# A change to a kernel

A Trainium2 kernel in raw Bass. Each change is traced through the code before it is run; then its result is given, and at the end why.

## The inputs

From the reference program:

~~~python
kernel_name = 'mk_macaron_d1_jaxref_r8_b83ca2'
~~~

The reference program's inputs, by name, type and shape:

~~~text
L0_attn_x: float32 [2, 1024, 256]
L0_attn_wq: float32 [256, 16, 128]
L0_attn_wk: float32 [256, 16, 128]
L0_attn_wv: float32 [256, 16, 128]
L0_attn_wo: float32 [16, 128, 256]
L0_ffn_gate_w: float32 [8, 256]
L0_ffn_w_up: float32 [704, 256]
L0_ffn_w_gate: float32 [704, 256]
L0_ffn_w_down: float32 [256, 704]
L0_ffn_up_A: float32 [8, 16, 256]
L0_ffn_up_B: float32 [8, 704, 16]
L0_ffn_gate_A: float32 [8, 16, 256]
L0_ffn_gate_B: float32 [8, 704, 16]
L0_ffn_down_A: float32 [8, 16, 704]
L0_ffn_down_B: float32 [8, 256, 16]
~~~

## The kernel

This version passes the check below. Parts that the changes do not touch are left out, as marked.

~~~python
from contextlib import ExitStack
import numpy as np
import concourse.bass as bass
from concourse import mybir
ALU = mybir.AluOpType
ACT = mybir.ActivationFunctionType
AX = mybir.AxisListType
F32 = mybir.dt.float32
F32R = mybir.dt.float32r
BF16 = mybir.dt.bfloat16
U32 = mybir.dt.uint32
I32 = mybir.dt.int32
# ... lines 13 to 20 left out
CHUNKS = TOKENS // CHUNK
CT = CHUNK // P
HEADS, HD = 16, 128
PAIRS = HEADS // 2
EXPERTS, RANK, HIDDEN = 8, 16, 704
ER = EXPERTS * RANK
FULL = HIDDEN // P
TAIL = HIDDEN - FULL * P
HT = FULL + 1
# ... lines 30 to 35 left out
OFF_A = KT * EXPERTS
BLOCK0 = OFF_A + KT * 2 * ER
BLOCK = 1152
AT_UP, AT_GATE, AT_LORA_UP, AT_LORA_GATE, AT_DOWN_A, AT_DOWN = 0, 256, 512, 640, 768, 896
TAIL_LORA_UP, TAIL_LORA_GATE, TAIL_DOWN_A, TAIL_DOWN, TAIL_DOWN_B = 256, 384, 512, 640, 896
FFN_COLS = BLOCK0 + HT * BLOCK
SPLITS = 1 + HT
EARLY_SPLITS = 4
MASK_ROWS = 4 * EXPERTS
ROUTE_CHAIN, ROUTE_MAX, ROUTE_SHIFTED, ROUTE_SUMMED = 12, 6, 7, 8
EX_M1, EX_D, EX_C1, EX_C2 = range(4)
EX_COLS = 4 * P
UM_UP, UM_UP_STEP, UM_GATE, UM_GATE_STEP = range(4)
U, G, S0, S1, D1, D2, OUT0, OUT1 = range(8)
MASK_BANK, SPREAD_BANKS = S0, [S1, S0, S1, S0]
FIRST_MASK_BANK, FIRST_SPREAD_BANKS = D1, [D2, D1, D2, D1]
LN_BANKS = [(U, G), (S0, S1), (D1, D2), (OUT0, OUT1)]
# ... lines 53 to 59 stand in the diff
T_LAG, PV_LAG, OUT_LAG = 2, 5, 8
ROPE_LAG = 2
PAIR_SPLITS_AT = {"o": 7, "v": 17, "k": 21, "q": 23}
DRAIN_STEPS = OUT_LAG + 1
EARLY_NORMS = 3
STATS_AT, STATS_STEP = [-11, -6, 6], [1, 1, 0]
NORM_AT, TURN_AT = [-1, 2, 7], [2, 3, 8]
DRAIN_SPLIT_AT, DRAIN_SPLITS = 3, EARLY_SPLITS
GROUPS_AT = [0, 1, 2, 3, 4, 6, 8, 10]
UNIT_GROUPS = 12
KINDS = ["v", "k", "q", "o"]
RAW_OF = {"k": 0, "q": 1, "v": 2, "o": 2}
def tile_groups(i):
    first = 1 - i % 2
    out = []
    while first <= i + 1 - i % 2:
        n = min(4, i + 2 - i % 2 - first)
# ... lines 77 to 79 left out
def build(nc, x_in, ffn_w, expand_w, attn_w, rope_w, out):
    with ExitStack() as ctx:
# ... lines 82 to 85 left out
        x_sb = sbuf(ctx, "x_sb", [P, TILES, D])
# ... lines 87 to 132 left out
        with ExitStack() as st:
# ... lines 134 to 136 left out
            for k in "kq":
# ... lines 138 to 147 left out
            for i in range(2):
                for kind in (q_h, q_l, k_h, k_l):
                    kind.append(sbuf(st, f"qk{i}_{len(q_h) + len(q_l) + len(k_h) + len(k_l)}", [P, SEQ], F32R))
# ... lines 151 to 211 left out
        dm_parts = sem("dm_parts")
# ... lines 213 to 215 left out
        out_done = sem("out_done")
        x_updated = sem("x_updated")
# ... lines 218 to 252 left out
        def rope_low_part(eng, index, u, k):
            eng.wait_ge(proj_high, index + 1)
            h, l = ((k_h, k_l), (q_h, q_l))[k % 2]
            cols = slice(512 * (k // 2), 512 * (k // 2) + 512)
            low(eng, l[u % 2][:, cols], rot[:, k % 2], h[u % 2][:, cols]).then_inc(proj_ready, 1)
# ... lines 258 to 283 left out
        def tile_at(p, t):
            return (p, t) if t >= 0 else (p - 1, t + STEPS)
# ... lines 286 to 290 left out
        def side_work(p, t, first, last):
            if t >= STEPS:
# ... lines 293 to 306 left out
        def misc_bank(t):
            return MISC_BANKS[t % SEQ_TILES] if t < STEPS else MISC_BANKS[-1]
        def rotation_to_end(p, t, first, last):
            if t < ROPE_LAG:
                work = None if first else side_work(p - 1, t - ROPE_LAG + STEPS, False, False)
# ... lines 312 to 314 left out
        def tile_of_step(p, t, lag, first):
            q, s = tile_at(p, t - lag)
            return None if (first and t < lag) or t - lag >= STEPS else (q, s)
# ... lines 318 to 337 left out
        def _(sp):
# ... lines 339 to 343 left out
            def load(p, kind):
                sp.dma_start(w_raw[RAW_OF[kind]][:], attn_w[p, KINDS.index(kind)]).then_inc(wa_loaded[kind], 16)
            def load_pair(p):
                for kind, last, count in (("k", "k", p), ("q", "q", p), ("v", "o", p), ("o", "v", p + 1)):
                    sp.wait_ge(wa_ready[last], count)
                    sp.nop(nofuse=True)
                    load(p, kind)
# ... lines 351 to 370 left out
            sp.wait_ge(scores_done, STEPS * PAIRS)
            load_expand()
            for c in range(CHUNKS - 1):
                sp.wait_ge(x_updated, 2 * (CHUNKS + c) + 2)
                sp.dma_start(out_view[c], chunk_tiles(c)).then_inc(stored, 16)
            for half in range(2):
                tiles = slice(CT // 2 * half, CT // 2 * half + CT // 2)
                sp.wait_ge(x_updated, 2 * (2 * CHUNKS - 1) + half + 1)
# ... lines 379 to 382 left out
        def _(pool):
# ... lines 384 to 392 left out
            def layer_norm(n, k=0):
                pool.wait_ge(ln_var, n + 1)
                pool.tensor_tensor(rstd[:, k], var_eps[:, k], minus_half[:], ALU.pow).then_inc(ln_rstd, 1)
# ... lines 396 to 415 left out
            def ffn_chunk(f, c):
                g = CHUNKS * f + c
                ahead = c < CHUNKS - 1
                for m in range(FULL):
                    if f == 0 and c > 0 and m == 2:
                        layer_norm(CHUNKS + c - 1)
                    if ahead and m == 4:
# ... lines 423 to 425 left out
                    if ahead and m == 3:
# ... lines 427 to 432 left out
            def ffn(f):
                if f == 0:
                    for c in range(CHUNKS):
                        layer_norm(c, c % 2)
                        if c == CHUNKS - 2:
                            split_ffn(f, 0)
                else:
                    layer_norm(2 * CHUNKS + EARLY_NORMS, EARLY_NORMS % 2)
# ... lines 441 to 450 left out
            def rope_sin(index, ch):
                pool.wait_ge(proj_swapped, index + 1)
                need(pool, proj_rot, index)
                pool.tensor_tensor(rot_sin[:], swapped[:], rope[:, 1, 512 * ch:512 * ch + 512], ALU.mult)\
                    .then_inc(proj_sin, 1)
            def attention(p, first, last):
                for t in range(STEPS + (DRAIN_STEPS if last else 0)):
                    q, s = tile_at(p, t - 1)
                    if s < STEPS and not (first and t == 0):
                        n = P * (s % SEQ_TILES + 1)
                        pool.wait_ge(inv_done, STEPS * q + s + 1)
                        pool.nop(nofuse=True)
                        pool.tensor_scalar(probs[s % 4][:, 0:n], probs[s % 4][:, 0:n], inv_sum[:, s % 4:s % 4 + 1], 1.0,
                                           ALU.mult, ALU.mult).then_inc(probs_ready, 1)
                    side = side_work(p, t, first, last)
                    if side and side[0] == "proj":
                        rope_sin(side[2], side[3] // 2)
                    turn = rotation_to_end(p, t, first, last)
                    if turn:
                        rope_low_part(pool, turn[2], turn[1], turn[3])
                    if last:
                        for c in range(EARLY_NORMS):
                            if t == STEPS + STATS_AT[c] + CT * STATS_STEP[c] + 1:
                                layer_norm(2 * CHUNKS + c, c % 2)
                        if 0 <= t - STEPS - DRAIN_SPLIT_AT - 1 < DRAIN_SPLITS:
# ... lines 476 to 487 stand in the diff
            attention(PAIRS - 1, False, True)
            ffn(1)
        @block.scalar
        def _(act):
            def split_ffn(f, n):
                act.wait_ge(w_loaded[n], 16 * (f + 1))
                at = block_cols(n)
                act.activation(w_h[:, at], w_in[:, at], ACT.Copy).then_inc(w_high, 1)
            def keep_logits(f, c):
                act.wait_ge(logitsT_done, 4 * f + c + 1)
                act.activation(logitsT(c), ps[0:EXPERTS, LOGIT_BANKS[c], :], ACT.Copy).then_inc(logitsT_kept, 1)
            def layer_norm_high(n, c, banks=(OUT0, OUT1)):
                for kt in range(KT):
                    act.wait_ge(xn_turned, KT * n + (kt + 1))
                    act.activation(xnT_h[:, kt, chunk_cols(c)], ps[:, banks[kt], :], ACT.Copy)\
                        .then_inc(xn_high, 1)
            def mask_high_part(g, bank):
# ... lines 505 to 522 left out
            def silu(g, m, j):
                rows, bank = (P, U) if m < FULL else (TAIL, G)
# ... lines 525 to 528 left out
            def hid_high_part(g, m, j):
                rows = P if m < FULL else TAIL
# ... lines 531 to 534 left out
            def mixed_high_part(g, m):
                rows = P if m < FULL else TAIL
# ... lines 537 to 543 left out
            def ffn_chunk(f, c):
                g = CHUNKS * f + c
                ahead = c < CHUNKS - 1
                for m in range(HT):
                    if ahead and m == 4:
# ... lines 549 to 551 left out
                    if ahead and m == 1:
                        mask_high_part(g + 1, MASK_BANK)
                    if ahead and m == 2:
                        keep_spread(g + 1, EX_C1, SPREAD_BANKS)
                    if f == 0 and c > 0 and m == 4:
                        layer_norm_high(CHUNKS + c - 1, c - 1, (S0, S1))
                    if m < FULL:
                        silu(g, m, 1)
                        hid_high_part(g, m, 0)
                    else:
                        if f == 0 and not ahead:
                            split_pair("k", 0)
                        hid_high_part(g, m, 0)
                        if f == 0 and not ahead:
                            split_pair("q", 0)
                            act.wait_ge(mixed_used, stage(g, FULL))
                            swap_halves(0, FIRST_PROJECTIONS[0])
                        silu(g, m, 1)
                    if ahead and m == 1:
                        keep_spread(g + 1, EX_M1, SPREAD_BANKS)
                        keep_spread(g + 1, EX_D, SPREAD_BANKS)
                    if ahead and m == 2:
                        keep_spread(g + 1, EX_C2, SPREAD_BANKS)
                    if ahead and m == 3:
                        um_high_part(g + 1, UM_UP)
                        um_high_part(g + 1, UM_UP_STEP)
                    if c == 0 and EARLY_SPLITS + m < SPLITS:
                        split_ffn(f, EARLY_SPLITS + m)
                    hid_high_part(g, m, 1)
                    if c > 0 and m == 0:
                        dm_high_part(g - 1)
# ... lines 583 to 588 stand in the diff
            def ffn(f):
                if f == 0:
                    for c in range(CHUNKS):
                        layer_norm_high(c, c, LN_BANKS[c])
                        split_ffn(f, c)
                        if c > 0:
                            keep_logits(f, c - 1)
                else:
                    layer_norm_high(2 * CHUNKS + EARLY_NORMS - 1, EARLY_NORMS - 1, LN_BANKS[EARLY_NORMS - 1])
                    act.wait_ge(y_added, 8 * PAIRS)
                    for c in range(EARLY_NORMS):
                        keep_logits(f, c)
                    layer_norm_high(2 * CHUNKS + EARLY_NORMS, EARLY_NORMS, LN_BANKS[EARLY_NORMS])
                keep_logits(f, CHUNKS - 1)
                act.wait_ge(expand_loaded, 16 * (f + 1))
                act.activation(expand[:].rearrange("p a b -> p (a b)"), expand_raw[:], ACT.Copy).then_inc(expand_ready, 1)
                act.wait_ge(route_chain, ROUTE_CHAIN * f + ROUTE_SHIFTED)
# ... lines 606 to 610 left out
            def split_pair(kind, p):
                act.wait_ge(wa_loaded[kind], 16 * (p + 1))
                if kind in "kq":
                    need(act, proj_done, 16 * p - (kind == "k"))
                elif kind == "v":
                    need(act, v_done, 8 * p)
                else:
                    need(act, y_done, 8 * p)
                act.activation(wa_h[kind][:].rearrange("p a b -> p (a b)"), w_raw[RAW_OF[kind]][:], ACT.Copy)\
                    .then_inc(wa_high[kind], 1)
# ... lines 621 to 625 left out
            def rope_high(index, u, k):
                act.wait_ge(proj_rot, index + 1)
                h = (k_h, q_h)[k % 2]
                act.activation(h[u % 2][:, 512 * (k // 2):512 * (k // 2) + 512], rot[:, k % 2], ACT.Copy)\
                    .then_inc(proj_high, 1)
# ... lines 631 to 634 left out
            def attention(p, first, last):
                for t in range(STEPS + (DRAIN_STEPS if last else 0)):
# ... lines 637 to 648 left out
                    if turn:
                        rope_high(turn[2], turn[1], turn[3])
# ... lines 651 to 656 left out
                    side = side_work(p, t, first, last)
                    if side and side[0] == "v":
                        value_high(side[2], side[1], side[3], misc_bank(t))
                    if t < STEPS:
                        view, a, n = score_view(t % 2, t % SEQ_TILES)
                        act.wait_ge(max_done, STEPS * p + t + 1)
# ... lines 663 to 665 left out
                                       bias=neg_max[:, t % 4:t % 4 + 1], scale=-1.0,
                                       accum_out=row_sum[:, t % 4:t % 4 + 1]).then_inc(exp_done, 1)
                    if first and t < 2:
                        rope_high(2 + t, 0, 2 + t)
                    if first and t == 0:
                        layer_norm_high(2 * CHUNKS - 1, CHUNKS - 1)
                    if side and side[0] == "proj":
                        swap_halves(side[2], misc_bank(t))
                    for kind, at in PAIR_SPLITS_AT.items():
                        if t == at and (kind == "o" or not last):
                            split_pair(kind, p + (kind != "o"))
                    if last:
                        for c in range(EARLY_NORMS):
                            if t == STEPS + TURN_AT[c] + 1:
                                layer_norm_high(2 * CHUNKS + c, c, LN_BANKS[c])
                        if 0 <= t - STEPS - DRAIN_SPLIT_AT < DRAIN_SPLITS:
                            if t == STEPS + DRAIN_SPLIT_AT:
# ... lines 683 to 689 stand in the diff
            split_pair("v", 0)
            swap_halves(3, FIRST_PROJECTIONS[3])
            attention(0, True, False)
            for p in range(1, PAIRS - 1):
                attention(p, False, False)
            attention(PAIRS - 1, False, True)
            ffn(1)
        @block.vector
        def _(dve):
            def layer_norm_stats(n, c, k=0):
                for tt in range(CT):
                    tile_stats(c, tt, k, tt == CT - 1)
                aggregate(n, k)
            def tile_stats(c, tt, k, is_last):
                ins = dve.bn_stats(stats[:, k, tt, :], x_sb[:, ds(CT * c + tt, 1), :].rearrange("p a d -> p (a d)"))
                if is_last:
                    ins.then_inc(ln_stats, 1)
            def aggregate(n, k):
                dve.wait_ge(ln_stats, n + 1)
                dve.nop(nofuse=True)
# ... lines 710 to 714 left out
            def layer_norm(n, c, k=0, dst=xn, ahead=0, tiles=range(CT)):
                if tiles[0] == 0:
                    dve.wait_ge(ln_rstd, n + 1)
                    need(dve, xn_turned, KT * (n - ahead))
                for tt in tiles:
                    ins = dve.tensor_scalar(dst[:, tt, :], x_sb[:, ds(CT * c + tt, 1), :].rearrange("p a d -> p (a d)"),
                                            mean_var[:, k, tt, 0:1], rstd[:, k, tt:tt + 1], ALU.subtract, ALU.mult)
                if tiles[-1] == CT - 1:
                    ins.then_inc(xn_ready, 1)
# ... lines 724 to 781 left out
            def update_x(g, c, banks=(0, 1)):
                for k in banks:
                    dve.wait_ge(out_done, 2 * g + (k + 1))
                    tiles = x_sb[:, ds(CT * c + 2 * k, 2), :].rearrange("p a d -> p (a d)")
                    dve.scalar_tensor_tensor(out=tiles, in0=ps[:, OUT0 + k, :], scalar=0.5, in1=tiles,
                                             op0=ALU.mult, op1=ALU.add).then_inc(x_updated, 1)
# ... lines 788 to 793 left out
            def mask_low_rank(g, s):
# ... lines 795 to 797 left out
                dve.tensor_tensor(part_sum[:, s % 2], ps[:, S1 if s < UM_GATE else S0, :], spread[:, g % 2, s % 2],
                                  ALU.mult).then_inc(um_raw, 1)
            def weigh_gate(g, m, j):
# ... lines 801 to 804 left out
                if m < FULL:
                    if m > 0:
                        dve.wait_ge(hid_low, 2 * FULL * g + 2 * m - 1 + j)
                    dve.wait_ge(gate_done, 2 * FULL * g + 2 * m + j + 1)
                    dve.tensor_tensor(hid[:, j], ps[:, G, :], spread[:, g % 2, EX_C1 + j], ALU.mult)\
                        .then_inc(gate_weighed, 1)
                else:
                    dve.wait_ge(hid_low, 2 * FULL * g + 2 * m - 1 + j)
                    dve.wait_ge(up_done, 2 * x + j + 1)
                    dve.tensor_tensor(hid[0:TAIL, j], ps[TAIL:2 * TAIL, G, :], spread[TAIL:2 * TAIL, g % 2, EX_C1 + j],
                                      ALU.mult).then_inc(gate_weighed, 1)
            def hidden(g, m, j):
                rows = P if m < FULL else TAIL
# ... lines 818 to 821 left out
            def mix(g, m):
                rows = P if m < FULL else TAIL
                x = stage(g, m)
                dve.wait_ge(hid_done, 2 * x + 2)
                if m > 0:
                    dve.wait_ge(mixed_low, FULL * g + m)
# ... lines 828 to 830 left out
            def tail_hid_low(g, j):
                dve.wait_ge(hid_high, 2 * stage(g, FULL) + j + 1)
                low(dve, hid_h[TAIL:P, j], hid[0:TAIL, j], hid_h[0:TAIL, j]).then_inc(tail_low, 1)
            def tail_mixed_low(g):
                dve.wait_ge(mixed_high, stage(g, FULL) + 1)
                low(dve, mixed_h[TAIL:P], mixed[0:TAIL], mixed_h[0:TAIL]).then_inc(tail_low, 1)
            def dm_part(g, j):
                dve.wait_ge(hid_used, 2 * stage(g, FULL) + j + 1)
                if j == 0:
                    dve.tensor_tensor(part_sum[:, 0], ps[:, D1, :], spread[:, g % 2, EX_M1], ALU.mult).then_inc(dm_parts, 1)
                else:
                    dve.scalar_tensor_tensor(out=part_sum[:, 1], in0=spread[:, g % 2, EX_D], scalar=0.0, in1=ps[:, D2, :],
                                             op0=ALU.max, op1=ALU.mult).then_inc(dm_parts, 1)
            def dm_sum(g):
                dve.wait_ge(dm_parts, 2 * g + 2)
# ... lines 846 to 854 left out
            def ffn_chunk(f, c):
                g = CHUNKS * f + c
                ahead = c < CHUNKS - 1
                norm = f == 0 and c > 0
                for m in range(HT):
                    if ahead and m == 0:
                        pad_mask(g + 1, c + 1)
                    if norm and m == 2:
                        dve.wait_ge(x_updated, 2 * g)
                        dve.nop(nofuse=True)
                        layer_norm_stats(CHUNKS + c - 1, c - 1)
                    if norm and m == 3:
                        layer_norm(CHUNKS + c - 1, c - 1)
                    if norm and m == 5:
                        layer_norm_low(CHUNKS + c - 1, c - 1, (S0, S1))
                    if ahead and m == 4:
                        mask_low_rank(g + 1, UM_GATE)
                        mask_low_rank(g + 1, UM_GATE_STEP)
                    weigh_gate(g, m, 0)
                    hidden(g, m, 0)
                    if c > 0 and m == 0:
                        dm_part(g - 1, 0)
                    if ahead and m == 1:
                        mask_low_part(g + 1, MASK_BANK)
                    if c > 0 and m == 1:
                        update_x(g - 1, c - 1)
# ... lines 881 to 891 stand in the diff
                    hidden(g, m, 1)
                    if c > 0 and m == 0:
                        dm_part(g - 1, 1)
                        dm_sum(g - 1)
                    mix(g, m)
                    if c > 0 and m == 0:
                        dm_low_part(g - 1)
                    if m == FULL:
                        tail_hid_low(g, 1)
# ... lines 901 to 916 stand in the diff
                    dve.memset(cm_pad[:], 0.0)
                    for c in range(CHUNKS + 1):
                        if c < CHUNKS:
                            dve.wait_ge(x_loaded[c], 16)
                            if c == 0:
                                dve.wait_ge(consts_made, 5)
                            layer_norm_stats(c, c, c % 2)
                        if c > 0:
                            layer_norm(c - 1, c - 1, (c - 1) % 2, xn_of(c - 1, 0), min(c - 1, 1))
                        if c > 1:
                            layer_norm_low(c - 2, c - 2, LN_BANKS[c - 2])
                else:
                    dve.wait_ge(y_added, 8 * PAIRS)
                    dve.nop(nofuse=True)
                    last = 2 * CHUNKS + EARLY_NORMS
                    layer_norm_stats(last, EARLY_NORMS, EARLY_NORMS % 2)
                    dve.memset(cm_pad[:], 0.0)
                    layer_norm_low(last - 1, EARLY_NORMS - 1, LN_BANKS[EARLY_NORMS - 1])
                    layer_norm(last, EARLY_NORMS, EARLY_NORMS % 2, xn_of(EARLY_NORMS, 1), 1)
# ... lines 936 to 940 left out
            def split_pair(kind, p):
                dve.wait_ge(wa_high[kind], p + 1)
                low(dve, wa_l[kind][:].rearrange("p a b -> p (a b)"), w_raw[RAW_OF[kind]][:],
                    wa_h[kind][:].rearrange("p a b -> p (a b)")).then_inc(wa_ready[kind], 1)
            def rope_cos(index, k, bank):
                dve.wait_ge(proj_done, index + 1)
                need(dve, proj_ready, index - 1)
                dve.tensor_tensor(rot[:, k % 2], ps[:, bank, :], rope[:, 0, 512 * (k // 2):512 * (k // 2) + 512],
                                  ALU.mult).then_inc(proj_cos, 1)
            def rope_sum(index, k):
                dve.wait_ge(proj_cos, index + 1)
                dve.wait_ge(proj_sin, index + 1)
                dve.tensor_tensor(rot[:, k % 2], rot[:, k % 2], rot_sin[:], ALU.add).then_inc(proj_rot, 1)
# ... lines 954 to 957 left out
            def invert_sum(p, t, first):
                tile = tile_of_step(p, t, 1, first)
                if tile:
                    q, s = tile
                    dve.wait_ge(exp_done, STEPS * q + s + 1)
                    dve.reciprocal(inv_sum[:, s % 4:s % 4 + 1], row_sum[:, s % 4:s % 4 + 1]).then_inc(inv_done, 1)
            def norm_early(n, c, d):
                k = c % 2
                if d == STATS_AT[c]:
                    dve.wait_ge(y_added, 8 * PAIRS - (6, 4, 2)[c])
                    dve.nop(nofuse=True)
# ... lines 969 to 973 left out
                if d == NORM_AT[c]:
                    if c == 0:
                        dve.wait_ge(proj_ready, UNITS * 4 * PAIRS)
                        dve.wait_ge(scores_done, STEPS * PAIRS - SEQ_TILES)
                    elif c == 1:
                        dve.wait_ge(scores_done, STEPS * PAIRS)
                    layer_norm(n, c, k, xn_of(c, 1), min(c, 1))
                if d == TURN_AT[c] + 1:
                    layer_norm_low(n, c, LN_BANKS[c])
            def attention(p, first, last):
                for t in range(STEPS + (DRAIN_STEPS if last else 0)):
                    y = out_of_step(p, t, OUT_LAG + 1, first)
                    if y:
                        b, c, index, _ = y
                        tiles = x_sb[:, SEQ_TILES * b + 2 * c:SEQ_TILES * b + 2 * c + 2, :].rearrange("p a d -> p (a d)")
                        dve.wait_ge(y_done, index + 1)
                        need(dve, y_added, index - 3)
                        dve.tensor_tensor(tiles, ps[:, misc_bank(t - 1), :], tiles, ALU.add).then_inc(y_added, 1)
                    turn = rotation_to_end(p, t, first, last)
                    if turn:
                        rope_sum(turn[2], turn[3])
                    if t % 2 == 1:
                        invert_sum(p, t, first)
                    if t < STEPS:
                        view, a, n = score_view(t % 2, t % SEQ_TILES)
                        dve.wait_ge(scores_done, STEPS * p + t + 1)
                        dve.nop(nofuse=True)
                        dve.tensor_tensor_reduce(out=view, in0=view,
                                                 in1=causal[:, SEQ - a * n:].rearrange("p (a n) -> p a n", a=a),
# ... lines 1003 to 1009 stand in the diff
                    tile = tile_of_step(p, t, T_LAG + 1, first)
                    if tile:
                        q, s = tile
                        i = s % SEQ_TILES
                        half = P * (i % 2)
                        for n, (slot, count) in enumerate(tile_groups(i)):
                            dve.wait_ge(pT_high, groups_before(q, s) + n + 1)
                            bank = T_BANK + (GROUPS_AT[i] + n) % 2
                            low(dve, pT_l[i // 2 % 2][:, slot:slot + count, half:half + P],
                                ps[:, bank, 0:P * count].rearrange("p (a b) -> p a b", a=count),
                                pT_h[i // 2 % 2][:, slot:slot + count, half:half + P]).then_inc(pT_ready, 1)
                    side = side_work(p, t, first, last)
                    if side and side[0] == "proj":
                        rope_cos(side[2], side[3], misc_bank(t))
                    elif side:
                        value_low(side[2], side[1], side[3], misc_bank(t))
                    chunk = chunk_of_step(p, t, PV_LAG + 1, first)
                    if chunk:
                        u, c, index, _, _ = chunk
                        h, l = ((oA_h[:, 256 * c:256 * c + 256], oA_l[:, 256 * c:256 * c + 256]) if u % 2 == 0
                                else (oB_h[:, c % 2], oB_l[:, c % 2]))
                        dve.wait_ge(o_high, index + 1)
                        low(dve, l, ps[:, PV_BANK, 0:256], h).then_inc(o_ready, 1)
                    if t % 2 == 0:
                        invert_sum(p, t, first)
                    for kind, at in PAIR_SPLITS_AT.items():
                        if t == at + 1 and (kind == "o" or not last):
                            split_pair(kind, p + (kind != "o"))
                    if last:
# ... lines 1039 to 1048 stand in the diff
                attention(p, False, False)
            attention(PAIRS - 1, False, True)
            ffn(1)
        @block.tensor
        def _(pe):
            def product(dst, w, x, start, stop, skip=False):
                pe.matmul(dst, w[0], x[0], start=start, stop=False, skip_group_check=skip)
                pe.matmul(dst, w[0], x[1], start=False, stop=False, skip_group_check=skip)
                return pe.matmul(dst, w[1], x[0], start=False, stop=stop, skip_group_check=skip)
            def xnT(kt, cols):
                return xnT_h[:, kt, cols], xnT_l[:, kt, cols]
            def layer_norm(n, src=xn, banks=(OUT0, OUT1)):
                pe.wait_ge(xn_ready, n + 1)
                for kt in range(KT):
                    if banks == (OUT0, OUT1):
                        need(pe, xnT_ready, KT * n - (KT - 1) + kt)
                    for tt in range(CT):
                        ins = pe.transpose(ps[:, banks[kt], P * tt:P * tt + P], src[:, tt, P * kt:P * kt + P], ident[:])
                    ins.then_inc(xn_turned, 1)
# ... lines 1068 to 1086 left out
            def bank_free(bank):
                if bank in bank_user:
                    kind, index = bank_user[bank]
                    pe.wait_ge({"proj": proj_swapped, "v": v_ready, "o": y_added}[kind], index + 1)
                elif bank == MISC_BANKS[-1]:
                    pe.wait_ge(xnT_ready, KT * 2 * CHUNKS)
            def project(index, u, k, bank):
                kind = "kq"[k % 2]
                h, l = wa_h[kind], wa_l[kind]
                head, b, at = u % 2, u // 2, 512 * (k // 2)
                cols = slice(SEQ * b + at, SEQ * b + at + 512)
                bank_free(bank)
# ... lines 1099 to 1103 left out
            def low_rank_products(g, c, gate):
                for kt in range(KT):
                    ins = product(ps[:, (S1, S0)[gate], :], (w_a(w_h, kt, gate), w_a(w_l, kt, gate)),
# ... lines 1107 to 1129 left out
            def down_a(g, m, j):
                if m < FULL:
                    pe.wait_ge(hid_low, 2 * FULL * g + 2 * m + j + 1)
                    ins = product(ps[:, D1 + j, :], (in_block(w_h, m, AT_DOWN_A), in_block(w_l, m, AT_DOWN_A)),
                                  (hid_h[:, j], hid_l[:, j]), m == 0, False)
                else:
                    pe.wait_ge(tail_low, 3 * g + j + 1)
                    pe.matmul(ps[:, D1 + j, :], in_block(w_h, m, TAIL_DOWN_A), hid_h[:, j], start=False, stop=False)
                    ins = pe.matmul(ps[:, D1 + j, :], in_block(w_l, m, TAIL_DOWN_A), hid_h[:, j], start=False, stop=True)
                ins.then_inc(hid_used, 1)
            def down(g, m):
                if m < FULL:
                    pe.wait_ge(mixed_low, FULL * g + m + 1)
                else:
                    pe.wait_ge(tail_low, 3 * g + 3)
                for tt in range(CT):
                    tok = slice(P * tt, P * tt + P)
                    dst = ps[:, OUT0 + tt // 2, D * (tt % 2):D * (tt % 2) + D]
                    if m < FULL:
# ... lines 1149 to 1156 left out
            def down_b(g):
                pe.wait_ge(dm_low, g + 1)
                for tt in range(CT):
                    cols = slice(P * tt, P * tt + P)
                    ins = product(ps[:, OUT0 + tt // 2, D * (tt % 2):D * (tt % 2) + D], (dm_h[:, cols], dm_l[:, cols]),
                                  (in_block(w_h, FULL, TAIL_DOWN_B, D), in_block(w_l, FULL, TAIL_DOWN_B, D)),
# ... lines 1163 to 1165 left out
            def slot_a(f, c, m):
# ... lines 1167 to 1177 left out
                if f == 0 and c > 0 and m == 4:
# ... lines 1179 to 1182 left out
                    layer_norm(CHUNKS + c - 1, xn, (S0, S1))
# ... lines 1184 to 1196 left out
            def ffn_chunk(f, c):
                g = CHUNKS * f + c
                for m in range(HT):
                    x = stage(g, m)
                    if c > 0 or m > 0:
                        before = (g, m - 1) if m > 0 else (g - 1, FULL)
# ... lines 1203 to 1206 left out
                    if m < FULL:
                        if before:
                            pe.wait_ge(silu_done, 2 * x if m > 0 else 2 * x - 2)
                            base(U, m, AT_UP, c)
                        lora(U, g, m, AT_LORA_UP, UM_UP).then_inc(up_done, 1)
                        if before:
# ... lines 1213 to 1215 left out
                            base(G, m, AT_GATE, c)
                        lora(G, g, m, AT_LORA_GATE, UM_GATE).then_inc(gate_done, 1)
# ... lines 1218 to 1225 left out
                        lora(U, g, m, AT_LORA_UP, UM_UP_STEP).then_inc(up_done, 1)
# ... lines 1227 to 1229 left out
                        lora(G, g, m, AT_LORA_GATE, UM_GATE_STEP).then_inc(gate_done, 1)
                        slot_b(f, c, m)
                        if m == 1 and c > 0:
                            pe.wait_ge(x_updated, 2 * g)
                        if before:
                            down(*before)
                    else:
                        pe.wait_ge(gate_weighed, 2 * x)
                        base(G, m, AT_UP, c)
                        lora(G, g, m, TAIL_LORA_UP, UM_UP, stop=False)
                        lora(G, g, m, TAIL_LORA_GATE, UM_GATE).then_inc(up_done, 1)
# ... lines 1241 to 1250 left out
                        lora(G, g, m, TAIL_LORA_UP, UM_UP_STEP, stop=False)
                        lora(G, g, m, TAIL_LORA_GATE, UM_GATE_STEP).then_inc(up_done, 1)
                        if last and f == 1:
                            down(*before)
            def first_projection(k):
                if k < 2:
                    pe.wait_ge(wa_ready["kq"[k]], 1)
                project(k, 0, k, FIRST_PROJECTIONS[k])
            def ffn(f):
                if f == 0:
                    pe.wait_ge(consts_made, 5)
                if f == 0:
                    for c in range(CHUNKS):
                        layer_norm(c, xn_of(c, 0), LN_BANKS[c])
                        if c > 0:
                            router_logits(f, c - 1)
                else:
# ... lines 1268 to 1270 left out
                    layer_norm(2 * CHUNKS + EARLY_NORMS, xn_of(EARLY_NORMS, 1), LN_BANKS[EARLY_NORMS])
# ... lines 1272 to 1278 left out
                base(U, 0, AT_UP, 0)
                base(G, 0, AT_GATE, 0)
                turn_mask(first, FIRST_MASK_BANK)
                pe.wait_ge(expand_ready, f + 1)
                pe.wait_ge(mask_high, first + 1)
                spread_out(first, EX_M1, FIRST_SPREAD_BANKS)
                pe.wait_ge(mask_low, first + 1)
                spread_out(first, EX_D, FIRST_SPREAD_BANKS)
                spread_out(first, EX_C1, FIRST_SPREAD_BANKS)
                spread_out(first, EX_C2, FIRST_SPREAD_BANKS)
                for c in range(CHUNKS):
                    ffn_chunk(f, c)
                last = first + CHUNKS - 1
                if f == 0:
                    pe.wait_ge(xnT_ready, KT * (2 * CHUNKS - 1))
                    first_projection(1)
                    first_projection(2)
                for j in range(2):
# ... lines 1297 to 1302 stand in the diff
                bank_free(bank)
                for half in range(2):
                    tok = SEQ * b + P * (2 * k + half)
                    for kt in range(KT):
                        ins = product(ps[:, bank, 256 * half:256 * half + 256], xnT(kt, slice(tok, tok + P)),
                                      (wa_h["v"][:, kt, :], wa_l["v"][:, kt, :]), kt == 0, kt == KT - 1)
                ins.then_inc(v_done, 1)
                bank_user[bank] = "v", index
            def side(p, t, first, last):
                work = side_work(p, t, first, last)
                if not work:
                    return
                kind, what, index, k = work
                if kind == "proj":
                    if t >= STEPS - SEQ_TILES and k < 2:
                        pe.wait_ge(wa_ready["kq"[k % 2]], p + 2)
                    project(index, what, k, misc_bank(t))
                else:
                    if first and t < SEQ_TILES and k == 0:
                        pe.wait_ge(wa_ready["v"], 1)
                    if t >= STEPS - SEQ_TILES and k == 0:
                        pe.wait_ge(wa_ready["v"], p + 2)
                    values(index, what, k, misc_bank(t))
            def scores(p, t, first):
                u, i = unit_of(t)
# ... lines 1328 to 1333 stand in the diff
                    pe.wait_ge(proj_ready, 4 * (UNITS * p + u) + 2 + i // 2)
                for part_at in range(a):
                    dst = ps[:, 2 * (t % 2) + part_at, 0:n]
                    keys = slice(n * part_at, n * part_at + n)
                    rows = slice(P * i, P * i + P)
                    ins = product(dst, (q_h[u % 2][:, rows], q_l[u % 2][:, rows]),
                                  (k_h[u % 2][:, keys], k_l[u % 2][:, keys]), True, True)
                ins.then_inc(scores_done, 1)
# ... lines 1342 to 1347 stand in the diff
                    for k in range(count):
                        kt = 2 * (i // 2) + 1 - (slot + k)
                        ins = pe.transpose(ps[:, bank, P * k:P * k + P], probs[s % 4][:, P * kt:P * kt + P], ident[:])
                    ins.then_inc(turned, 1)
            def weigh(u, c, index, q, s, first_unit):
                pe.wait_ge(pT_ready, groups_through(q, s))
                need(pe, o_ready, index)
                if first_unit:
                    pe.wait_ge(v_ready, c + 1)
                elif c == 0 and u % 2 == 0:
                    pe.wait_ge(v_ready, 4 * (2 * q + u // 2) + 4)
                head, b = u % 2, u // 2
                order = [1, 0] + list(range(2, 2 * c + 2))
                for slot in order:
                    kt = 2 * c + 1 - slot
                    w = tuple(v[:, b, kt, HD * head:HD * head + HD] for v in (v_h, v_l))
                    q = slice(P if slot == 0 else 0, 2 * P)
                    ins = product(ps[:, PV_BANK, q], w, (pT_h[c % 2][:, slot, q], pT_l[c % 2][:, slot, q]),
                                  slot == order[0], slot == order[-1], skip=True)
                ins.then_inc(pv_done, 1)
            def project_out(b, c, index, q, bank):
                if c == 0 and b == 0:
                    pe.wait_ge(wa_ready["o"], q + 1)
                pe.wait_ge(o_ready, 16 * q + 8 * b + 4 + c + 1)
                bank_free(bank)
                for half in range(2):
                    at = slice(256 * c + P * half, 256 * c + P * half + P)
                    for head in range(2):
                        o = ((oA_h[:, at], oA_l[:, at]) if head == 0 else
                             tuple(v[:, c % 2, P * half:P * half + P] for v in (oB_h, oB_l)))
                        ins = product(ps[:, bank, 256 * half:256 * half + 256], o,
                                      (wa_h["o"][:, head, :], wa_l["o"][:, head, :]), head == 0, head == 1)
                ins.then_inc(y_done, 1)
                bank_user[bank] = "o", index
            def attention(p, first, last):
# ... lines 1383 to 1393 stand in the diff
                    y = out_of_step(p, t, OUT_LAG, first)
                    if y:
                        project_out(*y, misc_bank(t))
                    tile = tile_of_step(p, t, T_LAG, first)
                    if tile:
                        turn(*tile)
                    for c in range(EARLY_NORMS if last else 0):
                        if t == STEPS + TURN_AT[c]:
                            if c == 0:
                                pe.wait_ge(exp_done, STEPS * PAIRS)
                            if c == 2:
                                pe.wait_ge(pT_ready, UNITS * UNIT_GROUPS * PAIRS)
                            layer_norm(2 * CHUNKS + c, xn_of(c, 1), LN_BANKS[c])
            ffn(0)
            attention(0, True, False)
            for p in range(1, PAIRS - 1):
                attention(p, False, False)
            attention(PAIRS - 1, False, True)
            ffn(1)
def pack_ffn(gate_w, w_up, w_gate, w_down, up_A, up_B, gate_A, gate_B, down_A, down_B):
    def by_kt(a):
        return a.reshape(KT, P, -1).transpose(1, 0, 2)
    def rows(a, m):
        if m < FULL:
            return a[P * m:P * m + P]
        return np.concatenate([a[P * FULL:], a[P * FULL:]], axis=0)
# ... lines 1420 to 1426 left out
    for m in range(FULL):
        cols = slice(P * m, P * m + P)
        parts += [by_kt(up[:, cols]), by_kt(gate[:, cols]), up_b[:, cols], gate_b[:, cols], rows(down_a, m), rows(down, m)]
    cut = FULL * P
    none = np.zeros((ER, TAIL), up_b.dtype)
    parts += [by_kt(np.concatenate([up[:, cut:], gate[:, cut:]], axis=1)),
              np.concatenate([up_b[:, cut:], none], axis=1), np.concatenate([none, gate_b[:, cut:]], axis=1),
              rows(down_a, FULL), rows(down, FULL), down_B.transpose(0, 2, 1).reshape(ER, D)]
# ... lines 1435 to 1460 left out
def kernel(**inputs):
# ... lines 1462 to 1474 left out
    args = [nc.dram_tensor(n, a.shape, mybir.dt.from_np(a.dtype), kind="ExternalInput").ap() for n, a in arrays.items()]
    out = nc.dram_tensor("out", (TOKENS, D), F32, kind="ExternalOutput").ap()
# ... lines 1477 to 1479 left out
~~~

## The check

Each version is built for the chip and then run in the instruction-level simulator with its race detector on. The run must end, and the outputs must be finite and agree with the reference within bounds. A version can fail by a data race, a semaphore race, a deadlock, NaN or inf, wrong values, a read of memory that it has not written, or a refusal by the build. The simulator fills memory that was never written with NaN and refuses most reads of bytes that still belong to an earlier tile. The race detector takes semaphore waits and drains, with what follows from them, as order. Queue order serves between TensorE's matmuls and transposes, except in the row-tile case below; on another engine it does not order a compute instruction's write after an earlier compute instruction's read, whatever the distance. It also counts as data races, when nothing orders them, two engines on one PSUM bank and 32-partition quadrant, reads included; two matmuls from different row tiles of one tiling mode into one bank and quadrant; and two Pool instructions in which different Q7 cores both read or both write the same 16 partitions, the cores being counted from each operand's start partition. A wait on an engine's compute instruction covers its earlier compute instructions. Most reads of SBUF or PSUM bytes last written under another tensor's name are refused, padding included.

## Change 1, to the kernel above

~~~diff
--- before.py
+++ after.py
@@ -53,7 +53,7 @@
 LOGIT_BANKS = [U, G, D2, U]
 TURNED_BANKS = [D1, D1, D1, OUT0]
 T_BANK, PV_BANK = 4, 6
-FIRST_PROJECTIONS = [U, S0, S1, G]
+FIRST_PROJECTIONS = [U, S1, S0, D1]
 MISC_BANKS = [1, 3, 7, 3, 7, 7, 7, 7]
 UNITS = 4
 STEPS = UNITS * SEQ_TILES
@@ -476,12 +476,10 @@
                             split_ffn(1, t - STEPS - DRAIN_SPLIT_AT - 1)
             ffn(0)
             pool.wait_ge(rope_loaded, 16)
-            rope_sin(0, 0)
-            rope_low_part(pool, 0, 0, 0)
-            rope_sin(1, 0)
-            layer_norm(2 * CHUNKS - 1)
-            rope_sin(2, 1)
-            rope_sin(3, 1)
+            for k in range(4):
+                rope_sin(k, k // 2)
+                if k == 2:
+                    layer_norm(2 * CHUNKS - 1)
             attention(0, True, False)
             for p in range(1, PAIRS - 1):
                 attention(p, False, False)
@@ -583,6 +581,7 @@
                     mixed_high_part(g, m)
                 if not ahead and f == 0:
                     act.activation(table_scratch[:], minus_half[:, 0:1], ACT.Exp)
+                    rope_high(0, 0, 0)
                     swap_halves(1, FIRST_PROJECTIONS[1])
                 if not ahead:
                     dm_high_part(g)
@@ -683,7 +682,6 @@
                                 act.wait_ge(scores_done, STEPS * PAIRS)
                             split_ffn(1, t - STEPS - DRAIN_SPLIT_AT)
             ffn(0)
-            rope_high(0, 0, 0)
             rope_high(1, 0, 1)
             swap_halves(2, FIRST_PROJECTIONS[2])
             act.wait_ge(out_done, 2 * CHUNKS)
@@ -881,11 +879,12 @@
                     if ahead and m == 3:
                         mask_low_rank(g + 1, UM_UP)
                         mask_low_rank(g + 1, UM_UP_STEP)
+                    if m == FULL and f == 0 and not ahead:
+                        split_pair("k", 0)
                     if m == FULL:
                         tail_hid_low(g, 0)
                     if m == FULL and f == 0 and not ahead:
-                        for kind in "kq":
-                            split_pair(kind, 0)
+                        split_pair("q", 0)
                         dve.wait_ge(rope_loaded, 16)
                         rope_cos(0, 0, FIRST_PROJECTIONS[0])
                     weigh_gate(g, m, 1)
@@ -901,16 +900,19 @@
                         tail_mixed_low(g)
                 if not ahead:
                     if f == 0:
+                        rope_sum(0, 0)
                         rope_cos(1, 1, FIRST_PROJECTIONS[1])
                     for j in range(2):
                         dm_part(g, j)
                     dm_sum(g)
                     if f == 0:
-                        rope_sum(0, 0)
+                        rope_low_part(dve, 0, 0, 0)
                     dm_low_part(g)
                     if f == 0:
+                        rope_cos(2, 2, FIRST_PROJECTIONS[2])
                         rope_sum(1, 1)
-                        rope_cos(2, 2, FIRST_PROJECTIONS[2])
+                        rope_low_part(dve, 1, 0, 1)
+                        rope_cos(3, 3, FIRST_PROJECTIONS[3])
                     update_x(g, c)
             def ffn(f):
                 if f == 0:
@@ -1003,7 +1005,8 @@
                                                  scale=-SCALE, scalar=HUGE, op0=ALU.add, op1=ALU.min,
                                                  accum_out=neg_max[:, t % 4:t % 4 + 1]).then_inc(max_done, 1)
                     if first and t < 2:
-                        rope_sum(2 + t, 2 + t)
+                        if t == 1:
+                            rope_sum(3, 3)
                         rope_low_part(dve, 2 + t, 0, 2 + t)
                     if first and t == 0:
                         layer_norm_low(2 * CHUNKS - 1, CHUNKS - 1)
@@ -1039,10 +1042,11 @@
                         for c in range(EARLY_NORMS):
                             norm_early(2 * CHUNKS + c, c, t - STEPS)
             ffn(0)
-            rope_low_part(dve, 1, 0, 1)
-            rope_cos(3, 3, FIRST_PROJECTIONS[3])
+            split_pair("v", 0)
+            rope_sum(2, 2)
+            dve.wait_ge(x_updated, 2 * CHUNKS)
+            dve.nop(nofuse=True)
             layer_norm_stats(2 * CHUNKS - 1, CHUNKS - 1)
-            split_pair("v", 0)
             layer_norm(2 * CHUNKS - 1, CHUNKS - 1, dst=xn_last)
             attention(0, True, False)
             for p in range(1, PAIRS - 1):
@@ -1297,6 +1301,7 @@
                     down_a(last, FULL, j)
                 down(last, FULL)
                 if f == 0:
+                    pe.wait_ge(dm_parts, 2 * last + 1)
                     first_projection(3)
                 down_b(last)
             def values(index, b, k, bank):
@@ -1328,6 +1333,8 @@
                 view, a, n = score_view(t % 2, i)
                 if not (first and t < 2):
                     pe.wait_ge(exp_done, STEPS * p + t - 1)
+                elif t == 1:
+                    bank_free(FIRST_PROJECTIONS[2])
                 if i in (4, 5):
                     bank_free(2 * (t % 2) + 1)
                 if i % 4 == 0:
@@ -1342,6 +1349,8 @@
             def turn(q, s):
                 i = s % SEQ_TILES
                 pe.wait_ge(probs_ready, STEPS * q + s + 1)
+                if q == 0 and s == 0:
+                    bank_free(FIRST_PROJECTIONS[3])
                 for n, (slot, count) in enumerate(tile_groups(i)):
                     need(pe, pT_ready, groups_before(q, s) + n - 1)
                     bank = T_BANK + (GROUPS_AT[i] + n) % 2
@@ -1383,11 +1392,14 @@
                 if not first:
                     bank_user.update({1: ("proj", 16 * p), 3: ("v", 8 * p + 1), 7: ("v", 8 * p + 3)})
                 for t in range(STEPS + (DRAIN_STEPS if last else 0)):
-                    if t < STEPS:
+                    if first and t == 0:
+                        side(p, t, first, last)
                         scores(p, t, first)
-                    side(p, t, first, last)
-                    if first and t == 0:
                         layer_norm(2 * CHUNKS - 1, xn_last)
+                    else:
+                        if t < STEPS:
+                            scores(p, t, first)
+                        side(p, t, first, last)
                     chunk = chunk_of_step(p, t, PV_LAG, first)
                     if chunk:
                         weigh(*chunk, first and chunk[0] == 0)
~~~

### Trace

1. The diff, hunk by hunk.
 - `FIRST_PROJECTIONS` goes from banks [0, 2, 3, 1] to [0, 3, 2, 4] (U, S1, S0, D1).
 - Pool: `rope_low_part(pool, 0, 0, 0)` goes; the order is `rope_sin` 0, 1, 2, `layer_norm(7)`, `rope_sin` 3.
 - ACT: `rope_high(0, 0, 0)` moves before `swap_halves(1)` and `dm_high_part`; it touches rot slot 0, k_h[0] and proj_high.
 - DVE, m == FULL: split "k" moves ahead of `tail_hid_low(g, 0)`; split "q" stays after it.
 - DVE, chunk end: `rope_sum(0)` is first; `rope_low_part` 0 and 1 and `rope_cos(3)` move ahead of `update_x`.
 - DVE attention: `rope_sum(2)` leaves t = 0; `rope_sum(3)` stays at t = 1.
 - DVE after ffn(0): split "v", `rope_sum(2)`, a wait on x_updated 2*CHUNKS, then the statistics.
 - PE: a dm_parts wait before `first_projection(3)`, `bank_free` of bank 2 at scores t = 1, `bank_free` of bank 4 at turn (0, 0), and `side` before `scores` at the first t = 0.

2. Bank 3 for projection 1 and bank 2 for projection 2. Last users are the mask products and the transposes of `layer_norm(CHUNKS + c - 1, xn, (S0, S1))`, n = 6 at c = 3 (CHUNKS = 4, as LN_BANKS shows). PE waits `xnT_ready, KT * (2 * CHUNKS - 1)`, that is all low parts through n = 6. The low part follows the ACT high copy. Exchanging the two banks is covered by the same wait.

3. Bank 4 for projection 3. Is D1 still being read? `dm_part(g, 0)` reads `ps[:, D1, :]` and makes dm_parts 2g+1 = 7. The new `pe.wait_ge(dm_parts, 2 * last + 1)` waits for exactly 7, so the DVE read is complete. The second part reads D2, bank 5, and need not be waited for here. `dm_part(3, 0)` itself waits hid_used from `down_a(last, FULL, 0)`, which PE issues before this wait. No cycle.

4. DVE order at the end: `tail_mixed_low`, sum 0, cos 1, dm_part 0, dm_part 1, dm_sum, low 0, dm_low, cos 2, sum 1, low 1, cos 3, `update_x`, split v, sum 2. ACT order: `swap_halves(0)`, silu 1, hid_high 1, mixed_high, Exp, high 0, swap 1, dm_high, high 1, swap 2, out_done 8, split v, swap 3. Does a cycle close?
 - sum 0 needs proj_sin 1, from Pool after swap 0, which ACT does before silu 1. DVE's cos 0 comes earlier.
 - cos 1 needs proj_done 2; PE issues projection 1 before the tail `down_a`, with "q" split by then.
 - low 0 needs proj_high 1; ACT high 0 needs only proj_rot 1.
 - dm_low needs ACT's dm_high, behind swap 1, and swap 1 has cos 1, issued before dm_sum.
 - cos 2 needs proj_done 3 and proj_ready 1. sum 1 needs proj_sin 2: swap 1, then Pool's `need(pool, proj_rot, 1)`, met by sum 0.
 - low 1 needs high 1, after dm_high. cos 3 needs proj_done 4, which PE gives before `down_b`.
 - `update_x` needs out_done 8; `down_b` needs dm_low 4, already given.
 The chain advances. The waits inside `swap_halves` are left out; cos and the previous sin are the ones its job implies, and both are available at each place.

5. Rot slots. cos 2 overwrites slot 0, read by high 0 (ACT) and low 0 (DVE). `need(dve, proj_ready, index - 1)` gives 1, and low 0 waited proj_high 1. cos 3 overwrites slot 1 after proj_ready 2. cos 4 or any later one needs proj_ready 3. The write-after-read cases are by semaphore, not by queue.

6. Does proj_ready have a mixed count now? Increments 1 to 4 all come from DVE, in order. Pool's first one in attention waits proj_high for a later index, which comes after DVE's `rope_sum` at t ≥ 2, and that is behind low 3 at t = 1. A wait on it covers low 3. The count is cleaner than before.

7. Split k before `tail_hid_low(g, 0)`: ACT does split k first at m == FULL and then hid_high 0, so wa_high["k"] arrives. ACT's split q comes after hid_high 0, and DVE keeps that order. PE's wait on wa_ready["k"] is met sooner.

8. Pool: `layer_norm(7)` waits ln_var 8; DVE's statistics come after sum 2, which needs proj_sin 3. `rope_sin(2)` is ahead of `layer_norm(7)` on Pool. `rope_sin(2)` needs proj_swapped 3 and proj_rot 2. `rope_sin(3)` needs proj_rot 3 and swap 3; ACT reaches swap 3 after its split v, with no Pool dependence. Closed.

9. Statistics of chunk 3 read x_sb just written by DVE. The old cover was proj_ready waits between. The Trainium skill's "VectorE: DVE Perf Modes" says a same-engine read after write needs a semaphore. The new `dve.wait_ge(x_updated, 2 * CHUNKS)` is 8, and `update_x` makes two per chunk, 7 and 8 for g = 3. It covers the earlier reads of stats and mean_var slot 0 as well.

10. PE at the first t = 0: `side` uses bank 1, now absent from `bank_user`, so `bank_free` waits for nothing. Is G free? Its last readers are silu(g, FULL, 1) and `weigh_gate(g, FULL, 1)`. `down_a(last, FULL, 1)` waits tail_low 3g+2, from `tail_hid_low(g, 1)`, behind hid_high and thus both readers. If the work is values, wa_ready["v"] comes from split v on DVE before any wait on scores, and ACT's split v waits for out_done 8 and for its load, wa_loaded["v"]. No cycle with `scores` behind it.

11. Scores t = 0 writes bank 0 after proj_ready 2; low 1 waited proj_high 2, which on ACT follows swap 0, while cos 0 is earlier on DVE. Scores t = 1 writes bank 2: the `elif t == 1` runs `bank_free(S0)`, proj_swapped 3. Side at t = 1, bank 3, finds ("proj", 1) and waits proj_swapped 2. Turn (0, 0) writes bank 4 after proj_swapped 4. Bank 5 is behind dm_low. Whether proj_swapped covers the cos read hangs on an unprinted line of `swap_halves`; `bank_free` already rests on it for every "proj" bank, and ACT and DVE reads of one bank must be ordered there anyway.

12. DVE at t = 0: low 2 waits proj_high 3 from ACT after exp, and sum 2 is done. At t = 1 sum 3 waits cos 3 and sin 3, both issued earlier. PE's `layer_norm(7)` after `scores` still precedes DVE's `layer_norm_low(7)`, with ACT's high copy between.

13. Earlier writes of k_h[0] (before the tail `down_a`) and q_l[0] (before `down_b`). Do they share bytes with live FFN buffers? The allocation lines are left out. What is printed hints at sharing with xn of f = 1 (`norm_early` waits scores_done) and perhaps early FFN weight pieces. By `rope_sum(0)`, `mixed_high` of the tail has passed, so every product of blocks 0 to 4 is over. Sharing with hid, spread or the tail block cannot be excluded, and no printed line shows it.

14. Forecast: every printed wait is met, and each moved bank has a fence. The riskiest new access is projection 3 into D1, closed by `pe.wait_ge(dm_parts, 2 * last + 1)`. The leftover risk is byte sharing in step 13. A pass is expected.

Verdict before the run: it passes the check (chance of passing: 80 in 100).

### Result

The version passed the check. It also gave the right result on a Trainium2 chip.

## Why change 1 passed

A near version failed with a data race:

~~~text
RaceCondition: Single-core race (core 0)
READ(x_sb) without proper synchronization with prior op WRITE(x_sb) which is DVE instruction #342, but this READ is only synchronized with DVE instructions through #340.
Prior Instruction I-6477 : DVE TensorScalarPtr wait:S[out_done]>=7 out=[dt.float32@x_sb_set+3072:[[4096, 128], [1, 512]]] in=[dt.float32@ps_set+3072:[[4096, 128], [1, 512]], 0.5, dt.float32@x_sb_set+3072:[[4096, 128], [1, 512]]] op0=AluOpType.mult reverse0=False op1=AluOpType.add reverse1=False apply_transpose=False is_tensor_scalar_addr=False is_scalar_tensor_tensor=True is_tensor_tensor_scan=False negate_second_output=False  update:S[x_updated]++1
[cut]
~~~

From that version to this one:

~~~diff
--- before.py
+++ after.py
@@ -479,5 +479,6 @@
             for k in range(4):
                 rope_sin(k, k // 2)
-            layer_norm(2 * CHUNKS - 1)
+                if k == 2:
+                    layer_norm(2 * CHUNKS - 1)
             attention(0, True, False)
             for p in range(1, PAIRS - 1):
@@ -1005,5 +1006,6 @@
                                                  accum_out=neg_max[:, t % 4:t % 4 + 1]).then_inc(max_done, 1)
                     if first and t < 2:
-                        rope_sum(2 + t, 2 + t)
+                        if t == 1:
+                            rope_sum(3, 3)
                         rope_low_part(dve, 2 + t, 0, 2 + t)
                     if first and t == 0:
@@ -1042,4 +1044,7 @@
             ffn(0)
             split_pair("v", 0)
+            rope_sum(2, 2)
+            dve.wait_ge(x_updated, 2 * CHUNKS)
+            dve.nop(nofuse=True)
             layer_norm_stats(2 * CHUNKS - 1, CHUNKS - 1)
             layer_norm(2 * CHUNKS - 1, CHUNKS - 1, dst=xn_last)
~~~

The easiest place to break is DVE's read of chunk 3 of `x_sb` in `layer_norm_stats(2 * CHUNKS - 1, CHUNKS - 1)`, soon after `update_x` wrote it. Before the change, `rope_low_part(dve, 1, 0, 1)` and `rope_cos(3, ...)` stood between. The latter's `need(dve, proj_ready, index - 1)` waits for 2, an increment DVE made after `update_x`, so it covered the writes. The change moves both ahead of `update_x`.

`dve.wait_ge(x_updated, 2 * CHUNKS)` restores the order: its 8 is both updates of chunk 3. The near version lacked it. Its message names the write with `out_done>=7` (g = 3, k = 0) at offset 3072, tile 12, synchronized only through #340. The reader is not named; likely it is the first `bn_stats`. The deciding rule is the check's, that waits make order; the Trainium skill's "VectorE: DVE Perf Modes" likewise says DRAIN does not make a same-engine read after write safe.

The other differing lines keep a cycle away. In the near version Pool's `layer_norm` stood behind `rope_sin(3, 1)`, which needs `proj_rot` 3, while DVE made that sum only in attention, after waiting on `ln_rstd`. That likely deadlock was not run to. Here `rope_sum(2, 2)` precedes the statistics, and Pool's norm follows `rope_sin(2, 1)`.

The trace in hindsight. The forecast was right. Step 9 decided it and named both the old cover and the new wait; step 8 placed Pool's norm correctly. One false remark in step 8: swap 3 comes "with no Pool dependence". ACT first passes `rope_high(1, 0, 1)`, which waits `proj_rot` 2, whose sum waits `proj_sin` 2 from Pool; that increment stands earlier on Pool, so no cycle follows.

Steps 4 and 11 rested on the left-out body of `swap_halves`, step 13 on left-out allocations and the unprinted place of the tail's `down(*before)` for f = 0. The pass settles for this version that no such race or cycle was met; the separate chip run gave the right result.

To carry over. When instructions are moved ahead of an in-place VectorE update, check whether a wait among them had ordered the next VectorE read of those bytes, and whether the replacement wait counts the last write.
